# A change to a kernel

A Trainium2 kernel in Tile for eight cores. Each change is traced through the code before it is run; then its result is given, and at the end why.

## The inputs

From the reference program:

~~~python
kernel_name = 'mk_macaron_d1_jaxref_r8_a8f6b9'
_drawn_inputs = setup_float32
def setup_float32(seed: int=0):
    np.random.seed(seed)
    _w = jnp.asarray
    def _L0_attn_setup():
        import jax, jax.numpy as jnp
        import numpy as np
        B, L = (2, 512)
        D_MODEL, D_INNER, D_STATE, D_CONV, DT_RANK = (128, 256, 16, 4, 64)
        EPS = 1e-05
        key = jax.random.key(0)
        ks = jax.random.split(key, 8)
        s = lambda k, shape, scale=0.02: jax.random.normal(k, shape, jnp.float32) * scale
        A_init = jnp.tile(jnp.arange(1, D_STATE + 1, dtype=jnp.float32), (D_INNER, 1))
        return {'x': jax.random.normal(ks[0], (B, L, D_MODEL), jnp.float32), 'W_in': s(ks[1], (D_MODEL, 2 * D_INNER)), 'conv_w': s(ks[2], (D_INNER, D_CONV), 0.2), 'conv_b': jnp.zeros((D_INNER,), jnp.float32), 'W_x': s(ks[3], (D_INNER, DT_RANK + 2 * D_STATE)), 'W_dt': s(ks[4], (DT_RANK, D_INNER), 0.1), 'b_dt': jnp.full((D_INNER,), -4.6, jnp.float32), 'A_log': jnp.log(A_init), 'D_skip': jnp.ones((D_INNER,), jnp.float32), 'W_out': s(ks[5], (D_INNER, D_MODEL)), 'ln_g': jnp.ones((D_MODEL,), jnp.float32), 'ln_b': jnp.zeros((D_MODEL,), jnp.float32)}
    _L0_attn_in = _L0_attn_setup()
    def _L0_ffn_setup():
        import jax, jax.numpy as jnp
        import numpy as np
        B, S, DIM, FFN, E = (4, 256, 128, 512, 8)
        key = jax.random.key(0)
        k0, k1, k2, k3 = jax.random.split(key, 4)
        scale = 0.02
        return {'hidden_states': jax.random.normal(k0, (B, S, DIM), jnp.float32), 'router_w': jax.random.normal(k1, (DIM, E), jnp.float32) * scale, 'router_b': jnp.zeros((E,), jnp.float32), 'w1': jax.random.normal(k2, (E, DIM, 2 * FFN), jnp.float32) * scale, 'w2': jax.random.normal(k3, (E, FFN, DIM), jnp.float32) * scale}
    _L0_ffn_in = _L0_ffn_setup()
    _d = {'L0_attn_x': _L0_attn_in['x'], 'L0_attn_W_in': _L0_attn_in['W_in'], 'L0_attn_conv_w': _L0_attn_in['conv_w'], 'L0_attn_conv_b': _L0_attn_in['conv_b'], 'L0_attn_W_x': _L0_attn_in['W_x'], 'L0_attn_W_dt': _L0_attn_in['W_dt'], 'L0_attn_b_dt': _L0_attn_in['b_dt'], 'L0_attn_A_log': _L0_attn_in['A_log'], 'L0_attn_D_skip': _L0_attn_in['D_skip'], 'L0_attn_W_out': _L0_attn_in['W_out'], 'L0_attn_ln_g': _L0_attn_in['ln_g'], 'L0_attn_ln_b': _L0_attn_in['ln_b'], 'L0_ffn_router_w': _L0_ffn_in['router_w'], 'L0_ffn_router_b': _L0_ffn_in['router_b'], 'L0_ffn_w1': _L0_ffn_in['w1'], 'L0_ffn_w2': _L0_ffn_in['w2']}
    _x0 = _d['L0_attn_x']
    _d['L0_attn_x'] = jax.random.normal(jax.random.fold_in(jax.random.key(0), 1), (2, 1024, 128), dtype=_x0.dtype)
    del _x0
    return _d
def setup_float32(seed=0):
    import zlib
    import numpy as np
    out = dict(_drawn_inputs(seed))
    spreads = {'L0_attn_conv_b': (0.0, 0.1),
     'L0_attn_b_dt': (-4.599999904632568, 0.6),
     'L0_attn_D_skip': (1.0, 0.2),
     'L0_attn_ln_g': (1.0, 0.2),
     'L0_attn_ln_b': (0.0, 0.1),
     'L0_ffn_router_b': (0.0, 0.8)}
    factors = {'L0_attn_W_x': 8.0,
     'L0_attn_W_dt': 8.0,
     'L0_attn_A_log': 8.0,
     'L0_ffn_router_w': 8.0,
     'L0_ffn_w1': 8.0,
     'L0_ffn_w2': 8.0}
    for name, (base, spread) in spreads.items():
        noise = np.random.default_rng([zlib.crc32(name.encode()), seed]).standard_normal(out[name].shape)
        drawn = base * np.exp(spread * noise) if base else spread * noise
        out[name] = jnp.asarray(drawn.astype(out[name].dtype))
    for name, factor in factors.items():
        out[name] = (out[name] * factor).astype(out[name].dtype)
    return out
def setup_inputs():
    return {k: jnp.asarray(v).astype(jnp.bfloat16) for k, v in setup_float32(0).items()}
~~~

## The kernel

This version passes the check below.

~~~python
import itertools
import concourse.bass as bass
from concourse import mybir
from concourse.libnrt import (
    PhysicalAddress,
    get_dma_mask_from_physical,
    logical_to_physical_core_id,
)
from concourse.kernels.custom_comms.operand import DstId, remote_transfer
F32 = mybir.dt.float32
F16 = mybir.dt.float16
BF = mybir.dt.bfloat16
U32 = mybir.dt.uint32
I32 = mybir.dt.int32
ACTF = mybir.ActivationFunctionType
ALU = mybir.AluOpType
POOL = mybir.EngineType.Pool
PEE = mybir.EngineType.PE
P = 128
T = 256
NE = 8
S = 16
SH = 8
BL = 64
NOV = 3
NB = NE + NOV
SLOTS = NB * BL
NG = NE // 2 + 2
ENG = 16
MINE = 1024
RM = 12582912.0
ACTE = mybir.EngineType.Activation
DVEE = mybir.EngineType.DVE
SPE = mybir.EngineType.SP
def input_shard_spec():
    return {
        "L0_attn_x": ("core_a", ("core_b", "hbm"), None),
        "L0_attn_A_log": (("core_b", "hbm"), None),
        "L0_attn_W_dt": (None, ("core_b", "hbm")),
        "L0_attn_b_dt": (("core_b", "hbm"),),
    }
def phys_of(arm, rank):
    base = arm.logical - arm.logical % 8
    return logical_to_physical_core_id(base + rank, arm.node_id_4, trn_type="TRN2")
def engines(ps, pds, per):
    taken, out = 0, []
    for pd in pds:
        free = get_dma_mask_from_physical(ps, pd) & ~taken
        mine = [e for e in range(ENG) if free >> e & 1][:per]
        assert len(mine) == per
        m = sum(1 << e for e in mine)
        taken |= m
        out.append(m)
    return out
def send(tcc, arm, moves, sem, per, local=None):
    ps = arm.pa.phys
    pds = [phys_of(arm, r) for r, _, _ in moves]
    masks = engines(ps, pds, per)
    tr = []
    for (r, src, dst), pd, m in zip(moves, pds, masks):
        pa = PhysicalAddress.from_phys(pd)
        tr.append(
            remote_transfer(
                dst_ids=[DstId(rid=pa.rid, pnc=pa.pnc)],
                dma_engine_mask=m,
                remote_sem=sem.sem,
                src=src,
                dst=dst,
            )
        )
    tcc.remote_dma_fused(tr, local_sem=local)
def kernel(tc, ins, outs):
    nc = tc.nc
    with (
        tc.tile_pool(name="sb", bufs=1) as sb,
        tc.tile_pool(name="rot", bufs=3) as rot,
        tc.tile_pool(name="dr", bufs=1, space=bass.MemoryType.DRAM) as dr,
        tc.manual_schedule(engines={ACTE, POOL, PEE, DVEE, SPE}),
    ):
        build(tc, nc, ins, outs, sb, rot, dr)
def build(tc, nc, ins, outs, sb, rot, dr):
    V, A, G, PE, SP = nc.vector, nc.scalar, nc.gpsimd, nc.tensor, nc.sync
    full = lambda t: t[tuple(slice(None) for _ in t.shape)]
    g = lambda k: full(ins["L0_attn_" + k])
    r = lambda k: full(ins["L0_ffn_" + k])
    out = full(outs[0])
    def st(name, shape, dt=F16):
        return sb.tile(shape, dt, name=name)
    def psum(name):
        return tc.tile_pool(name=name, bufs=1, space=bass.MemoryType.PSUM)
    def mm(o, l, x, a=True, z=True):
        PE.matmul(o, lhsT=l, rhs=x, start=a, stop=z)
    LNEXP = "natural_log_exp_and_others"
    RSQRT = "abs_reciprocal_sqrt_and_small"
    x_sb = st("x_sb", [P, 2, P], BF)
    SP.dma_start(out=x_sb[:], in_=g("x")[0].rearrange("(p j) d -> p j d", j=2))
    rw = st("rw", [P, NE], BF)
    A.dma_start(out=rw[:], in_=r("router_w"))
    rb = st("rb", [P, NE], BF)
    A.dma_start(out=rb[:], in_=r("router_b").partition_broadcast(P))
    A.preload_act_table_set(LNEXP)
    w1 = st("w1", [P, NE, 1024], BF)
    w2 = st("w2", [P, NE, 4, P], BF)
    for c in range(2):
        SP.dma_start(out=w1[:, 0, c * 512:(c + 1) * 512], in_=r("w1")[0][:, c * 512:(c + 1) * 512])
    SP.dma_start(out=w1[:, 1, :], in_=r("w1")[1])
    for e in range(2, NE, 2):
        SP.dma_start(out=w1[:, e:e + 2, :], in_=r("w1")[e:e + 2].rearrange("e p f -> p e f"))
    for e in range(0, NE, 2):
        SP.dma_start(out=w2[:, e:e + 2], in_=r("w2")[e:e + 2].rearrange("e (p k) d -> p e k d", k=4))
    w_in = st("w_in", [P, 512], BF)
    cw = st("cw", [P, 256, 4], BF)
    w_x = st("w_x", [P, 2, 96], BF)
    w_dt = st("w_dt", [64, 2, 64], BF)
    a_log = st("a_log", [P, SH], BF)
    w_out = st("w_out", [P, 2, P], BF)
    vecs = st("vecs", [2, 3, P], BF)
    ln_g = st("ln_g", [P, P], BF)
    ln_b = st("ln_b", [P, P], BF)
    def loads_of_the_mixer():
        SP.dma_start(out=w_in[:], in_=g("W_in"))
        SP.dma_start(out=cw[:], in_=g("conv_w").partition_broadcast(P))
        for i, k in enumerate(("conv_b", "D_skip")):
            SP.dma_start(out=vecs[:, i, :], in_=g(k).rearrange("(h p) -> h p", p=P))
        SP.dma_start(out=vecs[0:1, 2, :].rearrange("o (h c) -> o h c", h=2),
                     in_=g("b_dt").unsqueeze(0).unsqueeze(0).to_broadcast([1, 2, 64]))
        for hf in range(2):
            SP.dma_start(out=a_log[hf * 64:(hf + 1) * 64, :], in_=g("A_log")[:, hf * SH:(hf + 1) * SH])
        SP.dma_start(out=w_x[:], in_=g("W_x").rearrange("(h p) c -> p h c", p=P))
        SP.dma_start(out=w_dt[:], in_=g("W_dt").unsqueeze(1).to_broadcast([64, 2, 64]))
        SP.dma_start(out=w_out[:], in_=g("W_out").rearrange("(h p) c -> p h c", p=P))
        SP.dma_start(out=ln_g[:], in_=g("ln_g").partition_broadcast(P))
        SP.dma_start(out=ln_b[:], in_=g("ln_b").partition_broadcast(P))
    imprecise = dict(allow_small_or_imprecise_dtypes=True)
    ones16 = st("ones16", [P, P])
    V.memset(ones16[:], 1.0)
    fill = st("fill", [P, 256])
    V.memset(fill[:], 0.0)
    eps = st("eps", [P, 1], F32)
    V.memset(eps[:], 1e-5)
    nrm8 = st("nrm8", [P, NE], F32)
    V.memset(nrm8[:], -RM)
    id16 = st("id16", [P, P])
    G.affine_select(out=id16[:], in_=ones16[:], pattern=[[-1, P]], compare_op=ALU.is_equal,
                    fill=0.0, base=0, channel_multiplier=1)
    dconst = st("dconst", [P, NE], F32)
    G.iota(dconst[:], pattern=[[-BL, NE]], base=NE * BL - BL, channel_multiplier=0, **imprecise)
    V.tensor_scalar(dconst[:], dconst[:], BL * RM, None, ALU.add)
    U16 = st("U16", [P, P])
    G.affine_select(out=U16[:], in_=ones16[:], pattern=[[1, P]], compare_op=ALU.is_gt,
                    fill=0.0, base=0, channel_multiplier=-1)
    G.affine_select(out=U16[:], in_=U16[:], pattern=[[1, P]], compare_op=ALU.not_equal,
                    fill=float(-MINE), base=0, channel_multiplier=-1)
    iota8 = st("iota8", [P, NE], U32)
    G.iota(iota8[:], pattern=[[1, NE]], base=0, channel_multiplier=0)
    e64 = st("e64", [P, 2, NE])
    G.iota(e64[:, 0, :], pattern=[[BL, NE]], base=MINE, channel_multiplier=0, **imprecise)
    G.memset(e64[:, 1, :], -BL / 2)
    G.affine_select(out=e64[:], in_=e64[:], pattern=[[0, 2], [0, NE]], compare_op=ALU.is_equal,
                    fill=0.0, base=0, channel_multiplier=1)
    iotaB = st("iotaB", [P, BL])
    G.iota(iotaB[:], pattern=[[1, BL]], base=-MINE, channel_multiplier=0, **imprecise)
    iotaO = st("iotaO", [P, NOV * BL])
    G.iota(iotaO[:], pattern=[[1, NOV * BL]], base=NE * BL, channel_multiplier=0, **imprecise)
    iota3 = st("iota3", [1, NOV], F32)
    G.iota(iota3[:], pattern=[[1, NOV]], base=0, channel_multiplier=0, **imprecise)
    slotp = st("slotp", [P, NG], F32)
    G.iota(slotp[:, 0:5], pattern=[[P, 5]], base=0, channel_multiplier=1, **imprecise)
    G.iota(slotp[:, 5:NG], pattern=[[BL, 1]], base=(NE + 2) * BL, channel_multiplier=1, **imprecise)
    ysb = st("ysb", [P, NG, P])
    V.memset(ysb[:, 5, :], 0.0)
    rcs = st("rcs", [P, 1, NE], F32)
    halo = st("halo", [2, 2, 2, P])
    xcA = st("xcA", [64, 4, T])
    drA = st("drA", [64, 4, T])
    BA = st("BA", [P, 4, 2, S])
    CA = dr.tile([S, 4, T], F16, name="CA")
    Y = st("Y", [P, 2, T])
    fin = st("fin", [P, 8, 2, P], BF)
    V.memset(halo[:], 0.0)
    V.memset(fin[:, 0:5], 0.0)
    G.memset(fin[:, 5:8].rearrange("p q j d -> p (q j d)").bitcast(F32), 0.0)
    def warm(n, tile_):
        for _ in range(n):
            mm(tile_[:, 0:256], ones16[:], fill[:])
    def rstd(mv, tag):
        rs = rot.tile([P, 2], F32, name="rs" + tag)
        A.activation(rs[:], mv[:, :, 1], ACTF.Abs_reciprocal_sqrt, bias=eps[:])
        return rs
    def rstd_by_exp(mv, tag):
        rs = rot.tile([P, 2], F32, name="rs" + tag)
        A.activation(rs[:], mv[:, :, 1], ACTF.Ln, bias=eps[:])
        A.activation(rs[:], rs[:], ACTF.Exp, scale=-0.5)
        return rs
    def stats(src, tag, between=None):
        sb_ = rot.tile([P, 2, 6], F32, name="st" + tag)
        mv = rot.tile([P, 2, 2], F32, name="mv" + tag)
        for j in range(2):
            V.bn_stats(sb_[:, j, :], src(j))
        if between:
            between()
        for j in range(2):
            V.bn_aggr(mv[:, j, :], sb_[:, j, :])
        return mv
    def ffn(*args, **kw):
        with psum("psf") as ps:
            ffn_body(ps, *args, **kw)
    def ffn_body(ps, x, src, res, dst, tag):
        def bank():
            return ps.tile([P, 512], F32, name="q" + tag, bufs=6)
        def acc():
            return ps.tile([P, 512], F32, name="acc" + tag, bufs=2)
        first = tag == "1"
        xT = rot.tile([P, T], BF, name="xT" + tag, bufs=1)
        xTl = rot.tile([P, T], F16, name="xTl", bufs=1)
        pt = bank()
        warm(9 if first else 2, pt)
        if first:
            pr = acc()
            mm(pr[:, 0:NE], ones16[:], rw[:])
        mv = stats(src, "f", None if first else lambda: rest_of(V, 1))
        for j in range(2):
            mm(pt[:, j * P:(j + 1) * P], x[:, j, :], id16[:])
        if not first:
            ptl = acc()
            for j in range(2):
                mm(ptl[:, j * P:(j + 1) * P], xlo[:, j, :], id16[:])
        if not first:
            A.copy(xT[:], pt[:, 0:T])
        rs = (rstd_by_exp if first else rstd)(mv, "f")
        if first:
            V.tensor_copy(rcs[:, 0, :], pr[:, 0:NE])
        kk = rot.tile([P, 2, NE], F32, name="kk")
        kb = rot.tile([P, 2, NE], F32, name="kb")
        V.tensor_tensor(out=kk[:], in0=rcs[:].to_broadcast([P, 2, NE]), in1=mv[:, :, 0:1].to_broadcast([P, 2, NE]), op=ALU.mult)
        if first:
            V.tensor_copy(xT[:], pt[:, 0:T])
        else:
            V.tensor_copy(xTl[:], ptl[:, 0:T])
        sd = rot.tile([P, 2], F32, name="sd")
        V.scalar_tensor_tensor(out=sd[:], in0=mv[:, :, 1], scalar=1e-5, in1=rs[:], op0=ALU.add, op1=ALU.mult)
        V.tensor_tensor(out=kb[:], in0=rb[:].unsqueeze(1).to_broadcast([P, 2, NE]), in1=sd[:].unsqueeze(2).to_broadcast([P, 2, NE]), op=ALU.mult)
        V.tensor_tensor(out=kk[:], in0=kb[:], in1=kk[:], op=ALU.subtract)
        A.preload_act_table_set("silu_and_others")
        hrs = rot.tile([P, 2], F32, name="hrs")
        G.tensor_scalar(hrs[:], rs[:], -0.5, None, ALU.mult)
        xn = rot.tile([P, 2, P], F16, name="xn")
        for j in range(2):
            G.tensor_scalar(xn[:, j, :], src(j), mv[:, j, 0:1], rs[:, j:j + 1], ALU.subtract, ALU.mult)
        pl = acc()
        warm(3 if first else 4, pl)
        for j in range(2):
            mm(pl[:, j * NE:(j + 1) * NE], xT[:, j * P:(j + 1) * P], rw[:], True, first)
            if not first:
                mm(pl[:, j * NE:(j + 1) * NE], xTl[:, j * P:(j + 1) * P], rw[:], False, True)
        lg = rot.tile([P, 2, NE], F32, name="lg")
        V.tensor_tensor(out=lg[:], in0=pl[:, 0:2 * NE].rearrange("p (j e) -> p j e", j=2), in1=kk[:], op=ALU.add)
        mx = rot.tile([P, 2, 8], F32, name="mx")
        mi = rot.tile([P, 2, 8], U32, name="mi")
        oh = rot.tile([P, 2, NE], F16, name="oh")
        for j in range(2):
            V.max(mx[:, j, :], lg[:, j, :])
        for j in range(2):
            V.max_index(mi[:, j, :], mx[:, j, :], lg[:, j, :])
        hmx = rot.tile([P, 2], F32, name="hmx")
        V.scalar_tensor_tensor(out=hmx[:], in0=mx[:, :, 0], scalar=0.5, in1=rs[:], op0=ALU.mult, op1=ALU.mult)
        th = rot.tile([P, 2, NE], F32, name="th")
        sm = rot.tile([P, 2], F32, name="sm")
        mp = rot.tile([P, 2], F32, name="mp")
        def weight(j):
            A.activation(th[:, j, :], lg[:, j, :], ACTF.Tanh, bias=hmx[:, j:j + 1], scale=hrs[:, j:j + 1])
        weight(0)
        V.tensor_tensor(out=oh[:], in0=iota8[:].unsqueeze(1).to_broadcast([P, 2, NE]),
                        in1=mi[:, :, 0:1].to_broadcast([P, 2, NE]), op=ALU.is_equal)
        pk = acc()
        pr_ = acc()
        pr2 = bank()
        cs2 = pr2[:, 0:2 * NE].rearrange("p (j e) -> p j e", j=2)
        cs = pr_[:, 0:2 * NE].rearrange("p (j e) -> p j e", j=2)
        cq = pk[:, 2 * NE:4 * NE].rearrange("p (j e) -> p j e", j=2)
        cnt = pk[:, 4 * NE:5 * NE]
        warm(7 if first else 5, pk)
        for c in (cs, cs2):
            mm(c[:, 0, :], U16[:], oh[:, 0, :])
            mm(c[:, 1, :], ones16[:], oh[:, 0, :], True, False)
            mm(c[:, 1, :], U16[:], oh[:, 1, :], False, True)
        csS = rot.tile([P, 2, 2], F32, name="csS")
        A.copy(csS[:], cs2[:, :, 4:6])
        weight(1)
        mm(cnt, ones16[:], e64[:, 1, :], True, False)
        mm(cnt, ones16[:], oh[:, 0, :], False, False)
        mm(cnt, ones16[:], oh[:, 1, :], False, True)
        for j in range(2):
            mm(cq[:, j, :], ones16[:], e64[:, 0, :], True, False)
            if j:
                mm(cq[:, j, :], ones16[:], oh[:, 0, :], False, False)
            mm(cq[:, j, :], U16[:], oh[:, j, :], False, True)
        OH = rot.tile([P, 2, SLOTS], F16, name="OH", bufs=1)
        def pick(j, e0=0, e1=4):
            V.tensor_tensor(out=OH[:, j, e0 * BL:e1 * BL].rearrange("p (e r) -> p e r", r=BL),
                            in0=cs[:, j, e0:e1].unsqueeze(2).to_broadcast([P, e1 - e0, BL]),
                            in1=iotaB[:].unsqueeze(1).to_broadcast([P, e1 - e0, BL]), op=ALU.is_equal)
        for e in range(4, 6):
            for j in range(2):
                G.tensor_scalar(OH[:, j, e * BL:(e + 1) * BL], iotaB[:], csS[:, j, e - 4:e - 3], None, ALU.is_equal)
        def gather(t, lo, hi):
            for j in range(2):
                mm(t[:, 0:hi - lo], xn[:, j, :], OH[:, j, lo:hi], j == 0, j == 1)
        ov = rot.tile([P, NE], F32, name="ov")
        inc = rot.tile([P, NE], F32, name="inc")
        dd = rot.tile([P, NE], F32, name="dd")
        gq = rot.tile([P, 2, NE], F32, name="gq")
        pos = rot.tile([P, 2], F32, name="pos")
        p16 = rot.tile([P, 2], F16, name="p16")
        eq = rot.tile([1, NOV, NE], F32, name="eq")
        ef = rot.tile([1, NOV], F32, name="ef")
        ei = rot.tile([1, NOV], I32, name="ei")
        xs = rot.tile([P, SLOTS], F16, name="xs", bufs=1)
        ga, ga2, gb, go = bank(), bank(), bank(), bank()
        warm(3, ga)
        pick(0, 0, 2)
        V.tensor_scalar(ov[:], cnt, (1.0 - 1e-3) / BL, RM, ALU.mult, ALU.add)
        pick(1, 0, 2)
        gather(ga, 0, P)
        A.copy(xs[:, 0:P], ga[:, 0:P])
        V.tensor_tensor_scan(out=inc[:], data0=nrm8[:], data1=ov[:], initial=0.0, op0=ALU.add, op1=ALU.add)
        pick(0, 2, 4)
        V.scalar_tensor_tensor(out=dd[:], in0=ov[:], scalar=float(-BL), in1=dconst[:], op0=ALU.mult, op1=ALU.add)
        pick(1, 2, 4)
        gather(ga2, P, 2 * P)
        A.copy(xs[:, P:2 * P], ga2[:, 0:P])
        warm(2, go)
        V.scalar_tensor_tensor(out=dd[:], in0=inc[:], scalar=float(BL), in1=dd[:], op0=ALU.mult, op1=ALU.add)
        V.tensor_tensor(out=eq[:], in0=inc[0:1, :].unsqueeze(1).to_broadcast([1, NOV, NE]),
                        in1=iota3[:].unsqueeze(2).to_broadcast([1, NOV, NE]), op=ALU.is_le)
        V.scalar_tensor_tensor(out=gq[:], in0=cs, scalar=float(BL - MINE), in1=dd[:].unsqueeze(1).to_broadcast([P, 2, NE]),
                               op0=ALU.is_ge, op1=ALU.mult)
        pick(0, 6, 8)
        V.tensor_tensor(out=gq[:], in0=cq, in1=gq[:], op=ALU.add)
        V.reduce_sum(ef[:], eq[:], axis=mybir.AxisListType.X)
        pick(1, 6, 8)
        V.tensor_tensor(out=gq[:], in0=gq[:], in1=oh[:], op=ALU.mult)
        V.tensor_scalar(ei[:], ef[:], float(NE - 1), None, ALU.min)
        safe = "clamped to 0..7 above"
        _, evw = nc.values_load_multi_w_load_instructions(
            ei[:], engines=[POOL] if first else [POOL, SPE], min_val=0, max_val=NE - 1, skip_runtime_bounds_check_because=safe)
        copied = (2,) if first else (0, 1)
        wo1 = {b: rot.tile([P, 1024], BF, name=f"wo1{b}", bufs=1) for b in copied}
        for b in copied:
            G.tensor_copy(wo1[b][:], w1[:, bass.ds(evw[b], 1), :].rearrange("p a f -> p (a f)"))
        wo2 = rot.tile([P, NOV, 4, P], BF, name="wo2", bufs=1)
        for b in () if first else (2, 0, 1):
            SP.dma_start(out=wo2[:, b], in_=w2[:, bass.ds(evw[b], 1)].rearrange("p a k d -> p (a k) d"))
        if first:
            loads_of_the_mixer()
        V.reduce_sum(pos[:], gq[:], axis=mybir.AxisListType.X)
        V.tensor_scalar(th[:], th[:], 1.0, None, ALU.add)
        V.tensor_copy(p16[:], pos[:])
        for j in range(2):
            V.tensor_scalar(OH[:, j, 512:], iotaO[:], pos[:, j:j + 1], None, ALU.is_equal)
        OT = rot.tile([P, NG, T], F16, name="OT", bufs=1)
        posb = rot.tile([P, T], F16, name="posb")
        def back():
            ppb = acc()
            for j in range(2):
                mm(ppb[:, j * P:(j + 1) * P], p16[:, j:j + 1].to_broadcast([P, P]), id16[:])
            A.copy(posb[:], ppb[:, 0:T])
            for q in (0, 1, 2):
                G.tensor_scalar(OT[:, q, :], posb[:], slotp[:, q:q + 1], None, ALU.is_equal)
        def to_slot(*qs):
            for q in qs:
                V.tensor_scalar(OT[:, q, :], posb[:], slotp[:, q:q + 1], None, ALU.is_equal)
        ev = []
        def w1_of(b, half, k):
            if b < NE:
                w = w1[:, b, half * 512:(half + 1) * 512]
            elif b - NE in copied:
                w = wo1[b - NE][:, half * 512:(half + 1) * 512]
            else:
                w = w1[:, bass.ds(ev[b - NE], 1), half * 512:(half + 1) * 512].rearrange("p a f -> p (a f)")
            return w.rearrange("p (m k) -> p k m", k=4)[:, k, :]
        def w2_of(b, k):
            if b < NE:
                return w2[:, b, k, :]
            return wo2[:, b - NE, k, :]
        hh = rot.tile([P, NB, 4, BL], F16, name="hh", bufs=1)
        def up(step):
            qs = [bank(), bank()]
            n = len(step) * 256
            for half in range(2):
                for i, b in enumerate(step):
                    for k in range(4):
                        c = (4 * i + k) * BL
                        yield lambda c=c, b=b, half=half, k=k: mm(
                            qs[half][:, c:c + BL], w1_of(b, half, k), xs[:, b * BL:(b + 1) * BL])
            sa = rot.tile([P, 512], F16, name="sa")
            def gate():
                A.activation(sa[:, 0:n], qs[0][:, 0:n], ACTF.Silu)
            def evac():
                b0 = step[0]
                V.tensor_tensor(out=hh[:, b0:b0 + len(step)].rearrange("p b k t -> p (b k t)"), in0=qs[1][:, 0:n],
                                in1=sa[:, 0:n], op=ALU.mult)
            yield gate
            yield evac
        def run(gen):
            for f in gen:
                f()
        def mix(main, side, every):
            n = 0
            for f in main:
                f()
                n += 1
                if n % every == 0:
                    f2 = next(side, None)
                    if f2 is not None:
                        f2()
        def chain(*steps):
            for s_ in steps:
                yield from up(s_)
        run(up((0, 1)))
        gather(gb, 256, 512)
        A.copy(xs[:, 256:512], gb[:, 0:256])
        *s23, gate23, evac23 = up((2, 3))
        run(s23)
        gate23()
        _, vals = nc.values_load_multi_w_load_instructions(
            ei[:], engines=[PEE, ACTE, DVEE] if first else [PEE], min_val=0, max_val=NE - 1,
            skip_runtime_bounds_check_because=safe)
        ev.extend(vals)
        main = up((4, 5))
        run(itertools.islice(main, 8))
        gather(go, 512, SLOTS)
        A.copy(xs[:, 512:], go[:, 0:NOV * BL])
        back()
        evac23()
        side = chain((8, 9), (10,)) if first else chain((10,), (8, 9))
        V.reciprocal(th[:], th[:])
        to_slot(5)
        V.reduce_sum(sm[:], th[:], axis=mybir.AxisListType.X)
        to_slot(4)
        V.tensor_scalar(mp[:], sm[:], 4.0, -16.0, ALU.mult, ALU.add)
        mix(main, side, 2)
        if first:
            next(side)()
            next(side)()
        mix(up((6, 7)), side, 2)
        run(side)
        if first:
            for b, cp in ((0, A.copy), (1, V.tensor_copy), (2, V.tensor_copy)):
                cp(wo2[:, b].rearrange("p k d -> p (k d)"), w2[:, bass.ds(ev[b], 1)].rearrange("p a k d -> p (a k) d").rearrange("p k d -> p (k d)"))
        to_slot(3)
        V.reciprocal(mp[:], mp[:])
        ya, yb, yc, yd_, ye = acc(), bank(), bank(), acc(), bank()
        def down(blocks):
            for b in blocks:
                if b < 4:
                    o = ya[BL * (b % 2):BL * (b % 2) + BL, b // 2 * P:b // 2 * P + P]
                elif b < NE:
                    o = (yb if b < 6 else yc)[BL * (b % 2):BL * (b % 2) + BL, 0:P]
                elif b < NE + 2:
                    o = yd_[BL * (b - NE):BL * (b - NE + 1), 0:P]
                else:
                    o = ye[0:BL, 0:P]
                for k in range(4):
                    mm(o, hh[:, b, k, :], w2_of(b, k), k == 0, k == 3)
        last = 5 if first else 4
        def scatter(*qs):
            for j in range(2):
                for q in qs:
                    mm(py[j][:, 0:P], OT[:, q, j * P:(j + 1) * P], ysb[:, q, :], q == 0, q == last)
        down((0, 1, 2, 3))
        A.copy(ysb[:, 0:2, :].rearrange("p a b -> p (a b)"), ya[:, 0:256])
        down((4, 5))
        A.copy(ysb[:, 2, :], yb[:, 0:P])
        if not first:
            down((10,))
            A.copy(ysb[0:BL, 5, :], ye[0:BL, 0:P])
        down((6, 7))
        A.copy(ysb[:, 3, :], yc[:, 0:P])
        down((8, 9))
        if first:
            A.copy(ysb[:, 4, :], yd_[:, 0:P])
            A.preload_act_table_set(LNEXP)
            down((10,))
            V.tensor_copy(ysb[0:BL, 5, :], ye[0:BL, 0:P])
        else:
            V.tensor_copy(ysb[:, 4, :], yd_[:, 0:P])
        py = [bank(), bank()]
        scatter(0, 1, 2)
        scatter(9 - last, 3)
        scatter(last)
        for j in range(2):
            V.scalar_tensor_tensor(out=dst(j), in0=py[j][:, 0:P], scalar=mp[:, j:j + 1], in1=res(j),
                                   op0=ALU.mult, op1=ALU.add)
    def mixer(ps):
        def bb():
            return ps.tile([P, 1024], F32, name="bb", bufs=3)
        def acc():
            return ps.tile([P, 512], F32, name="acc", bufs=2)
        pv = acc()
        for i in range(2):
            mm(pv[:, 2 * i:2 * i + 2], vecs[:, i, :], id16[0:2, 0:2])
        mm(pv[:, 4:5], vecs[0:1, 2, :], id16[0:1, 0:1])
        cols = st("cols", [P, 5], F32)
        Wk = st("Wk", [P, 4, 256])
        for k in (3, 2, 1, 0):
            G.tensor_tensor(out=Wk[:, k, :], in0=w_in[:, 0:256], in1=cw[:, :, k], op=ALU.mult)
        I2 = st("I2", [P, 64])
        G.tensor_tensor(out=I2[:], in0=id16[:, 0:64], in1=id16[:, 64:128], op=ALU.add)
        Aneg = st("Aneg", [P, SH], F32)
        xn2 = st("xn2", [P, 2, P])
        mvb = stats(lambda j: x1[:, j, :], "b")
        V.tensor_copy(cols[:], pv[:, 0:5])
        A.activation(Aneg[:], a_log[:], ACTF.Exp)
        rsb = rstd_by_exp(mvb, "b")
        A.preload_act_table_set("silu_and_others")
        for j in (1, 0):
            V.tensor_scalar(xn2[:, j, :], x1[:, j, :], mvb[:, j, 0:1], rsb[:, j:j + 1], ALU.subtract, ALU.mult)
        for arm in tc.SwitchCoreId([POOL], n=256):
            rank = arm.logical % 8
            slot = 0 if (rank % 4) != 3 else 1
            send(tcc, arm, [((rank & 4) + ((rank + 1) & 3), xn2[P - 2:P, :, :], halo[:, slot, :, :])], s_halo, 8)
        G.tensor_scalar(Aneg[:], Aneg[:], -1.0, None, ALU.mult)
        tcc.wait_inc(s_halo, 8, acquire=[halo[:]])
        x1b = st("x1b", [P, 2, P], F32)
        for j in range(2):
            G.tensor_tensor(out=x1b[:, j, :], in0=x1[:, j, :], in1=ln_b[:], op=ALU.add)
        pt = [acc(), bb()]
        warm(8, pt[1])
        for j in (1, 0):
            mm(pt[j][:, 0:P], xn2[:, j, :], id16[:])
        xT = st("xT", [P, T])
        for j in (1, 0):
            V.tensor_copy(xT[:, j:T:2], pt[j][:, 0:P])
        pc = [bb(), bb()]
        warm(2, pc[0])
        hT = st("hT", [P, 4])
        ph = acc()
        def conv(h, *taps):
            for k in taps:
                sft = 3 - k
                mm(pc[h][:, sft:T], Wk[:, k, h * P:(h + 1) * P], xT[:, 0:T - sft], k == 3, False)
        def edge(h):
            for k in range(3):
                mm(pc[h][:, 0:3 - k], Wk[:, k, h * P:(h + 1) * P], hT[:, k + 1:4], False, k == 2)
        conv(0, 3, 2)
        for j in range(2):
            mm(ph[:, j:4:2], halo[:, 0, j, :], id16[0:2, 0:2])
        V.tensor_copy(hT[:], ph[:, 0:4])
        conv(0, 1, 0)
        conv(1, 3)
        edge(0)
        conv(1, 2, 1, 0)
        edge(1)
        pz = bb()
        for h in range(2):
            mm(pz[:, h * T:(h + 1) * T], w_in[:, 256 + h * P:256 + (h + 1) * P], xT[:])
        xc = st("xc", [P, 2, T])
        sz = st("sz", [P, 2, T])
        for h in range(2):
            A.activation(xc[:, h, :], pc[h][:, 0:T], ACTF.Silu, bias=cols[:, h:h + 1])
        pd = acc()
        warm(3, pd)
        for h in range(2):
            mm(pd[0:96, 0:T], w_x[:, h, :], xc[:, h, :], h == 0, h == 1)
        dbl = st("dbl", [96, T])
        A.copy(dbl[:], pd[0:96, 0:T])
        A.activation(sz[:].rearrange("p a b -> p (a b)"), pz[:, 0:512], ACTF.Silu)
        A.preload_act_table_set("softplus")
        pB = acc()
        for j in range(2):
            for h in range(2):
                mm(pB[:, j * S:(j + 1) * S], xc[:, h, j * P:(j + 1) * P], w_x[:, h, 64:80], h == 0, h == 1)
        BT = st("BT", [P, 2, S])
        V.tensor_copy(BT[:].rearrange("p a b -> p (a b)"), pB[:, 0:2 * S])
        for arm in tc.SwitchCoreId([POOL], n=256):
            rank = arm.logical % 8
            q, die = rank % 4, rank & 4
            send(tcc, arm, [(die + p, xc[(p % 2) * 64:(p % 2) * 64 + 64, p // 2, :], xcA[:, q, :]) for p in range(4)],
                 s_xc, 4, s_own)
            send(tcc, arm, [(die + p, dbl[0:64, :], drA[:, q, :]) for p in range(4)], s_dr, 4)
            send(tcc, arm, [(die + p, BT[:].rearrange("p j c -> p (j c)"), BA[:, q].rearrange("p j c -> p (j c)"))
                            for p in range(4)], s_b, 4)
            send(tcc, arm, [(die + p, dbl[80:96, :], CA[:, q, :]) for p in range(4)], s_c, 4)
            tcc.wait_inc(s_own, 16, acquire_for_writing=[xc[:]])
        tcc.wait_inc(s_dr, 16, acquire=[drA[:]])
        tcc.wait_inc(s_b, 16, acquire=[BA[:]])
        tcc.wait_inc(s_xc, 16, acquire=[xcA[:]])
        yd = st("yd", [P, 2, T])
        for h in range(2):
            V.scalar_tensor_tensor(out=yd[:, h, :], in0=xc[:, h, :], scalar=cols[:, 2 + h:3 + h], in1=sz[:, h, :],
                                   op0=ALU.mult, op1=ALU.mult)
        B8 = BA[:].rearrange("p q j c -> p (q j) c")
        NBD = 6
        Bds = [st(f"Bd{sl}", [P, 8, 2, P]) for sl in range(NBD)]
        BUs = {sl: st(f"BU{sl}", [P, 8, 2, 64]) for sl in range(NBD, SH)}
        B32 = st("B32", [P, 8, 2, SH - NBD], F32)
        def make_bd(sl, c):
            G.affine_select(out=Bds[sl][:, 4 * c:4 * c + 4],
                            in_=B8[:, 4 * c:4 * c + 4, sl:sl + SH + 1:SH].unsqueeze(3).to_broadcast([P, 4, 2, P]),
                            pattern=[[0, 4], [0, 2], [-1, P]], compare_op=ALU.is_equal, fill=0.0, base=0,
                            channel_multiplier=1)
        make_bd(0, 0)
        tcc.wait_inc(s_c, 16, acquire=[CA[:]])
        make_bd(0, 1)
        G.tensor_copy(B32[:], B8.rearrange("p i (hf s) -> p i hf s", hf=2)[:, :, :, NBD:])
        for sl in range(1, NBD):
            make_bd(sl, 0)
            make_bd(sl, 1)
        xcf = xcA[:].rearrange("p q t -> p (q t)")
        drf = drA[:].rearrange("p q t -> p (q t)")
        dtf = st("dt", [P, 4 * T], F32)
        u = st("u", [64, 4 * T])
        U8 = st("U8", [P, 8, 64])
        pdt = [acc(), acc()]
        warm(6, pdt[0])
        half = [slice(0, 512), slice(512, 1024)]
        for c in range(2):
            mm(pdt[c][:], w_dt[:].rearrange("p a b -> p (a b)"), drf[:, half[c]])
        pu = [bb(), bb()]
        for c in range(2):
            A.activation(dtf[:, half[c]], pdt[c][:], ACTF.Softplus, bias=cols[:, 4:5])
        warm(8, pu[0])
        A.preload_act_table_set(LNEXP)
        for c in range(2):
            V.tensor_tensor(out=u[:, half[c]], in0=dtf[0:64, half[c]], in1=xcf[:, half[c]], op=ALU.mult)
        pbs, dAs, hss, hCs = {}, {}, {}, {}
        todo = [(sl, i, hf) for sl in range(NBD, SH) for i in range(8) for hf in range(2)]
        def scale_u(n):
            for sl, i, hf in todo[:n]:
                A.activation(BUs[sl][:, i, hf, :], U8[:, i, :], ACTF.Copy, scale=B32[:, i, hf, sl - NBD:sl - NBD + 1])
            del todo[:n]
        def feed(sl):
            pbs[sl] = bb()
            if sl >= NBD:
                warm(7, pbs[sl])
                for i in range(8):
                    mm(pbs[sl][:, i * P:(i + 1) * P], BUs[sl][:, i].rearrange("p a b -> p (a b)"), id16[:])
                return
            for i in range(8):
                for hf in range(2):
                    mm(pbs[sl][hf * 64:(hf + 1) * 64, i * P:(i + 1) * P], U8[:, i, :], Bds[sl][:, i, hf, :])
        def decay(sl, a=0, z=1024):
            if sl not in dAs:
                dAs[sl] = rot.tile([P, 4 * T], F16, name="dA")
            A.activation(dAs[sl][:, a:z], dtf[:, a:z], ACTF.Exp, scale=Aneg[:, sl:sl + 1])
        pb0 = [acc(), acc()]
        for c in range(2):
            for i in range(4):
                mm(pu[c][:, i * 64:(i + 1) * 64], u[:, (4 * c + i) * P:(4 * c + i + 1) * P], id16[0:64, 0:64])
        for c in range(2):
            decay(0, 512 * c, 512 * c + 512)
            V.tensor_copy(U8[:, 4 * c:4 * c + 4].rearrange("p a b -> p (a b)"), pu[c][:, 0:256])
            if c == 0:
                warm(2, pb0[0])
            for i in range(4 * c, 4 * c + 4):
                for hf in range(2):
                    mm(pb0[c][hf * 64:(hf + 1) * 64, (i % 4) * P:(i % 4 + 1) * P], U8[:, i, :], Bds[0][:, i, hf, :])
        Cb = st("Cb", [P, SH, 4 * T])
        for sl in range(SH):
            for hf in range(2):
                SP.dma_start(out=Cb[hf * 64:(hf + 1) * 64, sl, :],
                             in_=CA[sl + SH * hf, :, :].rearrange("q t -> (q t)").partition_broadcast(64))
        ys = st("ys", [P, 2, T])
        on_pool = (1, 2, 3, 4, 5)
        LAST = SH - 1
        def scan(sl, a, z):
            if a == 0:
                hss[sl] = rot.tile([P, 4 * T], F16, name="hs", bufs=7)
                hCs[sl] = rot.tile([P, 4 * T], F16, name="hC", bufs=7)
            V.tensor_tensor_scan(out=hss[sl][:, a:z], data0=dAs[sl][:, a:z], data1=pbs[sl][:, a:z] if sl else pb0[a // 512][:],
                                 initial=0.0 if a == 0 else hss[sl][:, a - 1:a], op0=ALU.mult, op1=ALU.add)
        def times_c(sl, a, z):
            (G if sl in on_pool else V).tensor_tensor(out=hCs[sl][:, a:z], in0=hss[sl][:, a:z], in1=Cb[:, sl, a:z], op=ALU.mult)
        def ysum(sl, a=0, z=4):
            for q in range(a, z):
                o = 64 * (q % 2)
                mm(yacc[q // 2][o:o + 64, 0:T], I2[:], hCs[sl][:, q * T:(q + 1) * T], sl == 0, sl == LAST)
        for sl in range(1, 3):
            feed(sl)
            decay(sl)
        yacc = [acc(), acc()]
        scan(0, 0, 512)
        scan(0, 512, 1024)
        scale_u(2)
        feed(3)
        decay(3)
        scale_u(5)
        scan(1, 0, 1024)
        times_c(0, 0, 1024)
        ysum(0)
        feed(4)
        decay(4)
        scale_u(5)
        scan(2, 0, 1024)
        times_c(1, 0, 1024)
        feed(5)
        decay(5)
        scale_u(5)
        scan(3, 0, 1024)
        feed(6)
        times_c(2, 0, 1024)
        ysum(1)
        decay(6)
        scale_u(15)
        scan(4, 0, 1024)
        feed(7)
        times_c(3, 0, 1024)
        ysum(2)
        decay(7)
        A.preload_act_table_set(RSQRT)
        scan(5, 0, 1024)
        times_c(4, 0, 1024)
        ysum(3)
        scan(6, 0, 1024)
        times_c(5, 512, 1024)
        times_c(5, 0, 512)
        ysum(4)
        spare = bb()
        warm(7, spare)
        scan(7, 0, 1024)
        times_c(6, 0, 1024)
        ysum(5, 2, 4)
        ysum(6, 2, 4)
        times_c(7, 512, 1024)
        ysum(7, 2, 4)
        A.copy(ys[:, 1, :], yacc[1][:, 0:T])
        times_c(7, 0, 512)
        for sl in (5, 6, 7):
            ysum(sl, 0, 2)
        A.copy(ys[:, 0, :], yacc[0][:, 0:T])
        for arm in tc.SwitchCoreId([POOL], n=256):
            rank = arm.logical % 8
            q, die = rank % 4, rank & 4
            for c in (1, 0):
                send(tcc, arm, [(die + 2 * c + p, ys[64 * p:64 * p + 64, c, :],
                                 Y[(q % 2) * 64:(q % 2) * 64 + 64, q // 2, :]) for p in range(2)], s_y, 8)
        tcc.wait_inc(s_y, 32, acquire=[Y[:]])
        yg = st("yg", [P, 2, T])
        po = bb()
        warm(7, po)
        for j in range(2):
            for h in range(2):
                mm(po[:, j * 512:j * 512 + P], yd[:, h, j:T:2], w_out[:, h, :], h == 0, False)
        for h in range(2):
            V.tensor_tensor(out=yg[:, h, :], in0=Y[:, h, :], in1=sz[:, h, :], op=ALU.mult)
        for h in range(2):
            for j in range(2):
                mm(po[:, j * 512:j * 512 + P], yg[:, h, j:T:2], w_out[:, h, :], False, h == 1)
        warm(9, bb())
        mvc = stats(lambda j: po[:, j * 512:j * 512 + P], "c")
        rsc = rstd(mvc, "c")
        an = st("an", [P, 2, P], F32)
        for j in range(2):
            V.scalar_tensor_tensor(out=an[:, j, :], in0=po[:, j * 512:j * 512 + P], scalar=mvc[:, j, 0:1], in1=ln_g[:],
                                   op0=ALU.subtract, op1=ALU.mult)
        for j in range(2):
            V.scalar_tensor_tensor(out=x2[:, j, :], in0=an[:, j, :], scalar=rsc[:, j:j + 1], in1=x1b[:, j, :],
                                   op0=ALU.mult, op1=ALU.add)
            A.copy(xhi[:, j, :], x2[:, j, :])
        rest_of(G, 0)
    def rest_of(eng, j):
        eng.tensor_tensor(out=xlo[:, j, :], in0=x2[:, j, :], in1=xhi[:, j, :], op=ALU.subtract)
    xhi = st("xhi", [P, 2, P], BF)
    xlo = st("xlo", [P, 2, P])
    x1 = st("x1", [P, 2, P], F32)
    x2 = st("x2", [P, 2, P], F32)
    with tc.collective(replica_groups=[list(range(8))], sems=11,
                       shared_outs=[halo[:], xcA[:], drA[:], BA[:], CA[:], Y[:], fin[:]]) as tcc:
        s_halo, s_xc, s_dr, s_b, s_c, s_y, s_1, s_23, s_45, s_67, s_own = tcc.sems
        ffn(x_sb, lambda j: x_sb[:, j, :], lambda j: x_sb[:, j, :], lambda j: x1[:, j, :], "1")
        with psum("psm") as ps:
            mixer(ps)
        x3 = st("x3", [P, 2, P], BF)
        ffn(xhi, lambda j: x2[:, j, :], lambda j: x2[:, j, :], lambda j: x3[:, j, :], "2")
        sems = (None, s_1, s_23, s_23, s_45, s_45, s_67, s_67)
        spans = ((s_1, 1, 2), (s_23, 2, 4), (s_45, 4, 6), (s_67, 6, 8))
        for arm in tc.SwitchCoreId([POOL], n=256):
            rank = arm.logical % 8
            if rank:
                for j in range(2):
                    send(tcc, arm, [(0, x3[:, j, :], fin[:, rank, j, :])], sems[rank], 8)
            else:
                for sem, a, z in spans:
                    tcc.wait_inc(sem, (z - a) * 16, acquire=[fin[:, a:z]])
        of = out.rearrange("b (c p j) d -> p (b c) (j d)", c=4, p=P)
        SP.dma_start(out=of[:, 0], in_=x3[:].rearrange("p j d -> p (j d)"))
        for eng, (_, a, z) in zip((A, A, SP, SP), spans):
            eng.dma_start(out=of[:, a:z], in_=fin[:, a:z].rearrange("p q j d -> p q (j d)"))
~~~

## The check

Each version is built for the chip and then run in the instruction-level simulator with its race detector on. The run must end, and the outputs must be finite and agree with the reference within bounds. A version can fail by a data race, a semaphore race, a deadlock, NaN or inf, wrong values, a read of memory that it has not written, or a refusal by the build. The simulator fills memory that was never written with NaN and refuses most reads of bytes that still belong to an earlier tile. Tile gives a tile its slot at its first write; tiles of one tag take their slots in the order in which the code first writes them, while other ready work may be reordered; a deadlock over slots is found when the kernel is built.

## Change 1, to the kernel above

~~~diff
--- before.py
+++ after.py
@@ -231,16 +231,12 @@
         if first:
             V.tensor_copy(rcs[:, 0, :], pr[:, 0:NE])
         kk = rot.tile([P, 2, NE], F32, name="kk")
-        kb = rot.tile([P, 2, NE], F32, name="kb")
-        V.tensor_tensor(out=kk[:], in0=rcs[:].to_broadcast([P, 2, NE]), in1=mv[:, :, 0:1].to_broadcast([P, 2, NE]), op=ALU.mult)
         if first:
             V.tensor_copy(xT[:], pt[:, 0:T])
         else:
             V.tensor_copy(xTl[:], ptl[:, 0:T])
         sd = rot.tile([P, 2], F32, name="sd")
         V.scalar_tensor_tensor(out=sd[:], in0=mv[:, :, 1], scalar=1e-5, in1=rs[:], op0=ALU.add, op1=ALU.mult)
-        V.tensor_tensor(out=kb[:], in0=rb[:].unsqueeze(1).to_broadcast([P, 2, NE]), in1=sd[:].unsqueeze(2).to_broadcast([P, 2, NE]), op=ALU.mult)
-        V.tensor_tensor(out=kk[:], in0=kb[:], in1=kk[:], op=ALU.subtract)
         A.preload_act_table_set("silu_and_others")
         hrs = rot.tile([P, 2], F32, name="hrs")
         G.tensor_scalar(hrs[:], rs[:], -0.5, None, ALU.mult)
@@ -254,7 +250,12 @@
             if not first:
                 mm(pl[:, j * NE:(j + 1) * NE], xTl[:, j * P:(j + 1) * P], rw[:], False, True)
         lg = rot.tile([P, 2, NE], F32, name="lg")
-        V.tensor_tensor(out=lg[:], in0=pl[:, 0:2 * NE].rearrange("p (j e) -> p j e", j=2), in1=kk[:], op=ALU.add)
+        for j in range(2):
+            V.scalar_tensor_tensor(out=kk[:, j, :], in0=rcs[:, 0, :], scalar=mv[:, j, 0:1], in1=pl[:, j * NE:(j + 1) * NE],
+                                   op0=ALU.mult, op1=ALU.subtract)
+        for j in range(2):
+            V.scalar_tensor_tensor(out=lg[:, j, :], in0=rb[:], scalar=sd[:, j:j + 1], in1=kk[:, j, :],
+                                   op0=ALU.mult, op1=ALU.subtract)
         mx = rot.tile([P, 2, 8], F32, name="mx")
         mi = rot.tile([P, 2, 8], U32, name="mi")
         oh = rot.tile([P, 2, NE], F16, name="oh")
@@ -284,8 +285,8 @@
             mm(c[:, 0, :], U16[:], oh[:, 0, :])
             mm(c[:, 1, :], ones16[:], oh[:, 0, :], True, False)
             mm(c[:, 1, :], U16[:], oh[:, 1, :], False, True)
-        csS = rot.tile([P, 2, 2], F32, name="csS")
-        A.copy(csS[:], cs2[:, :, 4:6])
+        csS = rot.tile([P, 2, 3], F32, name="csS")
+        A.copy(csS[:], cs2[:, :, 4:7])
         weight(1)
         mm(cnt, ones16[:], e64[:, 1, :], True, False)
         mm(cnt, ones16[:], oh[:, 0, :], False, False)
@@ -300,7 +301,8 @@
             V.tensor_tensor(out=OH[:, j, e0 * BL:e1 * BL].rearrange("p (e r) -> p e r", r=BL),
                             in0=cs[:, j, e0:e1].unsqueeze(2).to_broadcast([P, e1 - e0, BL]),
                             in1=iotaB[:].unsqueeze(1).to_broadcast([P, e1 - e0, BL]), op=ALU.is_equal)
-        for e in range(4, 6):
+        hi = 6 if first else 7
+        for e in range(4, hi):
             for j in range(2):
                 G.tensor_scalar(OH[:, j, e * BL:(e + 1) * BL], iotaB[:], csS[:, j, e - 4:e - 3], None, ALU.is_equal)
         def gather(t, lo, hi):
@@ -335,26 +337,30 @@
                         in1=iota3[:].unsqueeze(2).to_broadcast([1, NOV, NE]), op=ALU.is_le)
         V.scalar_tensor_tensor(out=gq[:], in0=cs, scalar=float(BL - MINE), in1=dd[:].unsqueeze(1).to_broadcast([P, 2, NE]),
                                op0=ALU.is_ge, op1=ALU.mult)
-        pick(0, 6, 8)
+        pick(0, hi, 8)
         V.tensor_tensor(out=gq[:], in0=cq, in1=gq[:], op=ALU.add)
         V.reduce_sum(ef[:], eq[:], axis=mybir.AxisListType.X)
-        pick(1, 6, 8)
+        pick(1, hi, 8)
         V.tensor_tensor(out=gq[:], in0=gq[:], in1=oh[:], op=ALU.mult)
         V.tensor_scalar(ei[:], ef[:], float(NE - 1), None, ALU.min)
         safe = "clamped to 0..7 above"
         _, evw = nc.values_load_multi_w_load_instructions(
             ei[:], engines=[POOL] if first else [POOL, SPE], min_val=0, max_val=NE - 1, skip_runtime_bounds_check_because=safe)
-        copied = (2,) if first else (0, 1)
+        copied = (2,) if first else (0,)
         wo1 = {b: rot.tile([P, 1024], BF, name=f"wo1{b}", bufs=1) for b in copied}
         for b in copied:
             G.tensor_copy(wo1[b][:], w1[:, bass.ds(evw[b], 1), :].rearrange("p a f -> p (a f)"))
         wo2 = rot.tile([P, NOV, 4, P], BF, name="wo2", bufs=1)
-        for b in () if first else (2, 0, 1):
+        if not first:
+            wo1[2] = rot.tile([P, 1024], BF, name="wo12d", bufs=1)
+            SP.dma_start(out=wo1[2][:], in_=w1[:, bass.ds(evw[2], 1), :].rearrange("p a f -> p (a f)"))
+        for b in () if first else (0, 1, 2):
             SP.dma_start(out=wo2[:, b], in_=w2[:, bass.ds(evw[b], 1)].rearrange("p a k d -> p (a k) d"))
         if first:
             loads_of_the_mixer()
         V.reduce_sum(pos[:], gq[:], axis=mybir.AxisListType.X)
-        V.tensor_scalar(th[:], th[:], 1.0, None, ALU.add)
+        if first:
+            V.tensor_scalar(th[:], th[:], 1.0, None, ALU.add)
         V.tensor_copy(p16[:], pos[:])
         for j in range(2):
             V.tensor_scalar(OH[:, j, 512:], iotaO[:], pos[:, j:j + 1], None, ALU.is_equal)
@@ -374,7 +380,7 @@
         def w1_of(b, half, k):
             if b < NE:
                 w = w1[:, b, half * 512:(half + 1) * 512]
-            elif b - NE in copied:
+            elif b - NE in wo1:
                 w = wo1[b - NE][:, half * 512:(half + 1) * 512]
             else:
                 w = w1[:, bass.ds(ev[b - NE], 1), half * 512:(half + 1) * 512].rearrange("p a f -> p (a f)")
@@ -418,38 +424,60 @@
             for s_ in steps:
                 yield from up(s_)
         run(up((0, 1)))
-        gather(gb, 256, 512)
-        A.copy(xs[:, 256:512], gb[:, 0:256])
-        *s23, gate23, evac23 = up((2, 3))
-        run(s23)
-        gate23()
-        _, vals = nc.values_load_multi_w_load_instructions(
-            ei[:], engines=[PEE, ACTE, DVEE] if first else [PEE], min_val=0, max_val=NE - 1,
-            skip_runtime_bounds_check_because=safe)
-        ev.extend(vals)
-        main = up((4, 5))
-        run(itertools.islice(main, 8))
-        gather(go, 512, SLOTS)
-        A.copy(xs[:, 512:], go[:, 0:NOV * BL])
-        back()
-        evac23()
-        side = chain((8, 9), (10,)) if first else chain((10,), (8, 9))
-        V.reciprocal(th[:], th[:])
-        to_slot(5)
-        V.reduce_sum(sm[:], th[:], axis=mybir.AxisListType.X)
-        to_slot(4)
-        V.tensor_scalar(mp[:], sm[:], 4.0, -16.0, ALU.mult, ALU.add)
-        mix(main, side, 2)
+        def loads():
+            ev.extend(nc.values_load_multi_w_load_instructions(
+                ei[:], engines=[PEE, ACTE, DVEE] if first else [PEE], min_val=0, max_val=NE - 1,
+                skip_runtime_bounds_check_because=safe)[1])
         if first:
+            gather(gb, 256, 512)
+            A.copy(xs[:, 256:512], gb[:, 0:256])
+            *s23, gate23, evac23 = up((2, 3))
+            run(s23)
+            gate23()
+            loads()
+            main = up((4, 5))
+            run(itertools.islice(main, 8))
+            gather(go, 512, SLOTS)
+            A.copy(xs[:, 512:], go[:, 0:NOV * BL])
+            back()
+            evac23()
+            side = chain((8, 9), (10,))
+            V.reciprocal(th[:], th[:])
+            to_slot(5)
+            V.reduce_sum(sm[:], th[:], axis=mybir.AxisListType.X)
+            to_slot(4)
+            V.tensor_scalar(mp[:], sm[:], 4.0, -16.0, ALU.mult, ALU.add)
+            mix(main, side, 2)
             next(side)()
             next(side)()
-        mix(up((6, 7)), side, 2)
-        run(side)
-        if first:
+            mix(up((6, 7)), side, 2)
+            run(side)
             for b, cp in ((0, A.copy), (1, V.tensor_copy), (2, V.tensor_copy)):
                 cp(wo2[:, b].rearrange("p k d -> p (k d)"), w2[:, bass.ds(ev[b], 1)].rearrange("p a k d -> p (a k) d").rearrange("p k d -> p (k d)"))
-        to_slot(3)
-        V.reciprocal(mp[:], mp[:])
+            to_slot(3)
+            V.reciprocal(mp[:], mp[:])
+        else:
+            run(up((2, 3)))
+            loads()
+            back()
+            gather(gb, 256, 512)
+            A.copy(xs[:, 256:512], gb[:, 0:256])
+            gather(go, 512, SLOTS)
+            A.copy(xs[:, 512:], go[:, 0:NOV * BL])
+            G.tensor_scalar(th[:], th[:], 1.0, None, ALU.add)
+            one = rot.tile([P, 1], F32, name="one")
+            G.memset(one[:], 1.0)
+            G.tensor_tensor(out=th[:].rearrange("p j e -> p (j e)"), in0=one[:].to_broadcast([P, 2 * NE]),
+                            in1=th[:].rearrange("p j e -> p (j e)"), op=ALU.divide)
+            G.tensor_reduce(out=sm[:], in_=th[:], op=ALU.add, axis=mybir.AxisListType.X)
+            G.tensor_scalar(mp[:], sm[:], 4.0, -16.0, ALU.mult, ALU.add)
+            G.tensor_tensor(out=mp[:], in0=one[:].to_broadcast([P, 2]), in1=mp[:], op=ALU.divide)
+            to_slot(5)
+            to_slot(4)
+            run(up((4, 5)))
+            mix(up((6, 7)), chain((8, 9)), 1)
+            to_slot(3)
+            run(up((10,)))
         ya, yb, yc, yd_, ye = acc(), bank(), bank(), acc(), bank()
         def down(blocks):
             for b in blocks:
@@ -463,32 +491,34 @@
                     o = ye[0:BL, 0:P]
                 for k in range(4):
                     mm(o, hh[:, b, k, :], w2_of(b, k), k == 0, k == 3)
-        last = 5 if first else 4
+        last = 5
         def scatter(*qs):
             for j in range(2):
                 for q in qs:
                     mm(py[j][:, 0:P], OT[:, q, j * P:(j + 1) * P], ysb[:, q, :], q == 0, q == last)
+        py = None
         down((0, 1, 2, 3))
         A.copy(ysb[:, 0:2, :].rearrange("p a b -> p (a b)"), ya[:, 0:256])
         down((4, 5))
         A.copy(ysb[:, 2, :], yb[:, 0:P])
-        if not first:
-            down((10,))
-            A.copy(ysb[0:BL, 5, :], ye[0:BL, 0:P])
         down((6, 7))
         A.copy(ysb[:, 3, :], yc[:, 0:P])
         down((8, 9))
+        A.copy(ysb[:, 4, :], yd_[:, 0:P])
         if first:
-            A.copy(ysb[:, 4, :], yd_[:, 0:P])
             A.preload_act_table_set(LNEXP)
             down((10,))
             V.tensor_copy(ysb[0:BL, 5, :], ye[0:BL, 0:P])
+            py = [bank(), bank()]
+            scatter(0, 1, 2)
+            scatter(4, 3)
         else:
-            V.tensor_copy(ysb[:, 4, :], yd_[:, 0:P])
-        py = [bank(), bank()]
-        scatter(0, 1, 2)
-        scatter(9 - last, 3)
-        scatter(last)
+            py = [bank(), bank()]
+            scatter(0, 1)
+            down((10,))
+            V.tensor_copy(ysb[0:BL, 5, :], ye[0:BL, 0:P])
+            scatter(2, 3, 4)
+        scatter(5)
         for j in range(2):
             V.scalar_tensor_tensor(out=dst(j), in0=py[j][:, 0:P], scalar=mp[:, j:j + 1], in1=res(j),
                                    op0=ALU.mult, op1=ALU.add)
~~~

### Trace

1. Hunks in order.
- Router bias: `kb` and the early `kk` arithmetic go. Two `scalar_tensor_tensor` pairs now form `kk` from `rcs`, `mv` and `pl`, then `lg` from `rb`, `sd` and `kk`.
- `csS` becomes [P, 2, 3], copied from `cs2[:, :, 4:7]`.
- `hi` is 6 in the first FFN and 7 in the second. Pool builds `OH` for experts 4..hi-1, and V picks hi..8.
- Second FFN: `copied = (0,)`; `wo1[2]` is a new tile `wo12d` filled by an SP DMA; the `wo2` order becomes 0, 1, 2; V's `th + 1` is dropped.
- `w1_of` tests `wo1` instead of `copied`.
- The middle section splits. The first branch keeps its order. The second runs `up((2, 3))`, `loads()`, `back()`, both gathers, a Pool weight chain with a new tile `one`, then the remaining ups.
- Tail: `last = 5` always, and `ysb[:, 4]` is always copied by A. In the second FFN `py` is first written before `ye`.

2. Is the logit algebra unchanged? The old code gave `kk = rb*sd - rcs*mean` and `lg = pl + kk`. Now `kk[:, j] = rcs*mean - pl` and `lg[:, j] = rb*sd - kk`, which is `rb*sd - rcs*mean + pl`. The value is the same apart from fp32 rounding. Only a near-tie in `V.max` could route differently, on a difference near 1e-7. Each instruction has one PSUM input (`pl`), and the Trainium skill's PSUM page allows VectorE one tensor input from PSUM. The scalars `mv[:, j, 0:1]` and `sd[:, j:j + 1]` are F32 [P, 1], and `sd` is still written before them. `rcs` is written only in the first FFN, as `rcs[:, 0, :]`, and both FFNs read it. No reader of `kb` is left.

3. Are the `OH` columns all covered? In the second FFN, Pool writes e = 4, 5, 6 with `csS` index e-4 = 0, 1, 2, within width 3. V writes 0:2, 2:4 and `pick(j, 7, 8)`, whose shapes are [P, 1, 64], as well as 512:704. That gives 0..703 without gap. The first FFN has 4, 5 on Pool and 6:8 on V, as before. The local `hi` is shadowed by the parameter in `gather(t, lo, hi)`, so `gather` sees its own bound. Pool reads `csS` in SBUF, not PSUM.

4. Does block 8, 9 or 10 lose its weights in the second FFN? Block 8 is `wo1[0]`, copied by G with `evw[0]` on POOL. Block 9 is absent from `wo1`, so it reads `w1[:, bass.ds(ev[1], 1)]`; `ev` is filled by `loads()` for PEE before `chain((8, 9))` runs. Block 10 is `wo1[2]`, filled by `SP.dma_start` with `evw[2]`, and SPE is in that load's engine list. The DMA has 1024 BF16 per partition on both sides. `wo12d` is a name distinct from the first FFN's `wo12`, while `wo11` disappears, so the space is even. All three `wo2` blocks are loaded.

5. PSUM tag `q` has 6 slots. First writes in the second FFN: pt, pr2, ga, ga2, go (by `warm(2, go)`), then u01a as the sixth. u01b needs pt, read by `A.copy(xT...)`. u23a needs pr2, read by `A.copy(csS...)`. u23b and gb need ga and ga2, read by the two `xs` copies. Each reader precedes its successor in program order. u45a and u45b reuse the u01 pair after `gate` and `evac`. Then `mix(up((6, 7)), chain((8, 9)), 1)` writes u67a, u89a, u67b, u89b. Those are four live banks; the earlier ones (u23, gb, go, u45) all have readers issued before. Each generator yields 16 matmuls plus gate and evac, 18 items, so with every = 1 both end together and nothing of (8, 9) is left unrun.

6. Tail of the same tag: yb, yc, py0, py1, ye. That is five, at most six, so `scatter(0, 1)` holding py while ye is written does not block. u10a and u10b are released by `evac` of block 10, which V issues before its `ye` copy.

7. Tag `acc` has 2 slots: ptl, pl, pk, pr_, ppb, ya, yd_. ppb needs pk, whose last readers (`ov` and the `cq` add) sit on V long before. ya needs pr_, last read by V's picks and `gq`. yd_ needs ppb, read by `A.copy(posb...)`. No cycle is visible.

8. Could the engines wait on each other in the new order? PE: up(2,3), register load, `back`, gb, go, up(4,5). `back` needs `p16`, which V writes before evac01. gb needs `OH` from Pool, queued before Pool's `evw` load. go needs `OH[:, j, 512:]`, on V before evac01. A runs gate23, `posb`, then the two `xs` copies, matching PE's order. Pool takes `OT` 0..2 after `posb`, then the weight chain; V needs Pool only for `mp` at the end. `to_slot(5)`, `(4)`, `(3)` follow `posb`. Acyclic.

9. Pool weight chain. `th` comes from A's two `weight` calls; Pool adds 1, divides `one` by it, reduces to `sm` [P, 2], scales, divides. `one` is memset before both reads. This gives 1/(1+t), its sum over 8, then 1/(4s-16), equal to the old reciprocals. All operands are F32 in SBUF, so the PSUM ban does not bite. Is ALU `divide`, or a free-axis `tensor_reduce`, allowed on Pool? The Trainium skill names VectorE for free-axis reduces but forbids neither on GpSimd, and it does not say about `divide`. The printed lines cannot settle this, and it stays as the residual risk.

10. Does the down-projection sum stay whole? `last = 5`, so `py[j]` starts at q = 0 and stops at q = 5, with 0, 1 | 2, 3, 4 | 5 in the second FFN and 0, 1, 2 | 4, 3 | 5 in the first: each q once. The interposed `down((10,))` writes ye, another bank, so its `start` clears no bits of py; the skill's PSUM page limits the clear to one bank. `ysb[64:128, 5]` is zero from `V.memset(ysb[:, 5, :], 0.0)`, and `OT[:, 5]` is built by `to_slot(5)` in both branches.

11. Weighing: no ordering, slot, value or coverage fault was found. The riskiest new data access is block 10's read of `wo12d`, closed by the `SP.dma_start(out=wo1[2][:], ...)` on which Tile orders it. What could still fail is a build refusal of Pool's `divide` or `tensor_reduce`. The forecast is a pass.

Verdict before the run: it passes the check (chance of passing: 77 in 100).

### Result

The version was refused by the build.

~~~text
AssertionError: tensor_tensor on nc.gpsimd: divide with in0 dt.float32, in1 dt.float32 and out dt.float32 has no Pool-engine datapath: with a floating-point out the Pool engine runs only pow, or add, subtract and mult on floating-point inputs (neuron-cc: NCC_IBIR766 "the Pool engine only supports pow/add/subtract/mult for float TensorTensor", or NCC_IXCG966 / NCC_IXCG083 when in0 is a 32- or 64-bit integer); use nc.vector.tensor_tensor
~~~

## Trying a fix

Step 9 of the trace left Pool's `divide` open as a residual risk, and the build settles it: `tensor_tensor on nc.gpsimd` has no datapath for `divide` with dt.float32 in0, in1 and out. `one` over `th` and `one` over `mp` both match. The reciprocals must run on VectorE, as in the passing version.

~~~diff
--- before.py
+++ after.py
@@ -466,11 +466,8 @@
             A.copy(xs[:, 512:], go[:, 0:NOV * BL])
             G.tensor_scalar(th[:], th[:], 1.0, None, ALU.add)
-            one = rot.tile([P, 1], F32, name="one")
-            G.memset(one[:], 1.0)
-            G.tensor_tensor(out=th[:].rearrange("p j e -> p (j e)"), in0=one[:].to_broadcast([P, 2 * NE]),
-                            in1=th[:].rearrange("p j e -> p (j e)"), op=ALU.divide)
+            V.reciprocal(th[:], th[:])
             G.tensor_reduce(out=sm[:], in_=th[:], op=ALU.add, axis=mybir.AxisListType.X)
             G.tensor_scalar(mp[:], sm[:], 4.0, -16.0, ALU.mult, ALU.add)
-            G.tensor_tensor(out=mp[:], in0=one[:].to_broadcast([P, 2]), in1=mp[:], op=ALU.divide)
+            V.reciprocal(mp[:], mp[:])
             to_slot(5)
             to_slot(4)
~~~

Both divides go, and `V.reciprocal` on the same F32 tiles already builds in the first FFN. V now waits for Pool's add and scale. Pool's add follows `OT` 0..2, which need only `posb`, fed from the earlier `p16`, so no cycle arises. No tile is added and `one` disappears. The first refusal may have hidden a second: the free-axis `G.tensor_reduce` stays on Pool, unproven by any printed line. That is the main weight against a pass. Chance of passing: 66 in 100.

The patched version was refused by the build.

~~~text
AssertionError: assertion failed: (engine == EngineType::DVE &&
matches!(axis, AxisListType::X | AxisListType::XY | AxisListType::XYZ |
AxisListType::XYZW)) ||
(engine == EngineType::Pool &&
matches!(axis, AxisListType::C | AxisListType::XYZWC))
~~~

### A second try, on top of the first

The first try's cause was right and both divides are gone, but its patch fell short: a second refusal that the divides hid now shows. The assertion lets DVE reduce over axis X, XY, XYZ or XYZW, and Pool only over C or XYZWC. The message names no line. The one reduce on Pool among the printed lines is `G.tensor_reduce(out=sm[:], in_=th[:], op=ALU.add, axis=mybir.AxisListType.X)`, which change 1 added and whose axis is X. The sum runs over the 8 experts of [P, 2, NE] within a partition, so C would sum the wrong thing. A repair can sum along X on VectorE. `V.reduce_sum(sm[:], th[:], ...)` does that in the first FFN, and it sits after the `V.reciprocal` that makes its input. Pool keeps the add and the scaling.

~~~diff
--- before.py
+++ after.py
@@ -467,5 +467,5 @@
             G.tensor_scalar(th[:], th[:], 1.0, None, ALU.add)
             V.reciprocal(th[:], th[:])
-            G.tensor_reduce(out=sm[:], in_=th[:], op=ALU.add, axis=mybir.AxisListType.X)
+            V.reduce_sum(sm[:], th[:], axis=mybir.AxisListType.X)
             G.tensor_scalar(mp[:], sm[:], 4.0, -16.0, ALU.mult, ALU.add)
             V.reciprocal(mp[:], mp[:])
~~~

The replacement is the first FFN's own line on the same shapes, so this assertion cannot recur from it. Pool keeps two `tensor_scalar` calls with mult and add, forms it already runs elsewhere. V waits for Pool's add, then sums; Pool scales `sm`; V inverts `mp`. The handoffs follow one another without a cycle, and no tile is added. A fault in the rest of the change, such as slots, `wo12d` or the split logit arithmetic, has not yet been tested by a run and could still show. Chance of passing: 83 in 100.

The patched version passed the check.

The run confirms that both refusals are gone and that the patched version passes, though not on a chip. The patch cures the fault. It gives up three Pool steps, two quotients and the sum, so the chain passes between V and Pool.

Two statements were too strong. "The reciprocals must run on VectorE": the first message leaves Pool pow, untried here. "forms it already runs elsewhere": Pool's other `tensor_scalar` calls have no add.

## Why change 1 failed

Two rules decide the case, and both come from the messages. With a floating-point output, Pool's `tensor_tensor` runs only pow, or add, subtract and mult on floating-point inputs. Its `tensor_reduce` takes axis C or XYZWC, while one along X belongs to VectorE. Before the change, `V.reciprocal` and `V.reduce_sum` kept all of this work on VectorE in both FFNs.

On a chip. The build refuses this version, so no program exists and nothing reaches a chip.

The trace in hindsight. Step 9 is the deciding one. It asked "Is ALU `divide`, or a free-axis `tensor_reduce`, allowed on Pool?", left both as "residual risk", and step 11 still forecast a pass; the build refused both. Legality was thus assumed from silence. The printed code held a warning: the original used `V.reciprocal` for both quotients and `V.reduce_sum` for the sum. Its float `G.tensor_tensor` calls used only mult and add, plus a subtract through `rest_of(G, 0)`; divide on Pool was new in this change, and so was a reduce. The operand dtypes, all F32, were noted correctly, but only the PSUM ban was tested against them.

Step 2 says that each instruction has one PSUM input, `pl`. That holds for the `kk` pair only: the `lg` pair reads `rb`, `sd` and `kk`, all in SBUF. The conclusion stands, since no instruction has two.

To carry over. When a change moves float arithmetic from VectorE to Pool, check each `tensor_tensor` operation against the set that Pool runs with a float output: pow, add, subtract and mult. A `divide` that stands in for a VectorE `reciprocal` is refused at build. Check each reduce's axis too: a `tensor_reduce` along X stays on VectorE, since Pool takes only C or XYZWC.
